# A change to a kernel

A Trainium2 kernel in raw Bass. Each change is traced through the code before it is run; then its result is given, and at the end why.

## The inputs

From the reference program:

~~~python
kernel_name = 'mk_gnn_preln_d2_gnn_r8_b7bef5'
~~~

The reference program's inputs, by name, type and shape:

~~~text
x: float32 [12500, 32]
src: int32 [200000]
dst: int32 [200000]
edge_attr_16: float32 [200000, 16]
L0_gnn_w1a: float32 [48, 96]
L0_gnn_b1a: float32 [96]
L0_gnn_w1b: float32 [96, 96]
L0_gnn_b1b: float32 [96]
L0_gnn_w2a: float32 [128, 48]
L0_gnn_b2a: float32 [48]
L0_gnn_w2b: float32 [48, 32]
L0_gnn_b2b: float32 [32]
~~~

## The kernel

This version passes the check below. Parts that the changes do not touch are left out, as marked.

~~~python
from contextlib import ExitStack
import concourse.bass as bass
from concourse import mybir
FP32 = mybir.dt.float32
BF16 = mybir.dt.bfloat16
FP16 = mybir.dt.float16
# ... lines 7 to 12 stand in the diff
P = 128
N = 12500
E = 200000
DN = 32
DE = 16
DI = DN + DE
DH = 2 * DI
STEPS = 10
ALPHA = 0.1
EPS = 1e-5
J = -(-N // P)
NP = P * J
NL = N - P * (J - 1)
G = 16
T = 1568
# ... lines 28 to 32 left out
ZB = 7
ZJ = J // ZB
ZW = ZJ * DN
SLOTS = 2
KC = 14
CHUNKS = J // KC
WD = 4
# ... lines 40 to 46 stand in the diff
    return tile.rearrange("p (j d) -> p j d", d=d)
def spread_over(column, d=DN):
    return column.unsqueeze(2).broadcast_to([P, J, d])
def row_vector(v):
# ... lines 51 to 56 left out
        self.keys = dram("edge_keys", (EP, 2))
        self.running = dram("running_sums", (P, TD, DH))
        self.counts = dram("edge_counts", ((J + SLOTS) // 2, P, CHUNKS, 2, KC, P), U8)
class Kept:
    def __init__(self, nc, ctx, dram, tag):
        self.tag, self.dram = tag, dram
        sb = lambda name, shape, dt=FP32: ctx.enter_context(nc.sbuf_tensor(f"{name}_{tag}", shape, dt))
        self.banks = ctx.enter_context(nc.psum_tensor(f"banks_{tag}", [P, 8, 512], FP32))
# ... lines 65 to 70 left out
        self.out_cap = sb("out_cap", [P, J])
        self.in_inv = sb("in_inv", [P, J])
        self.src_norm = sb("src_norm", [P, J])
        self.dst_norm = sb("dst_norm", [P, J])
        self.iota = sb("iota_row", [P, P])
        self.iota16 = sb("iota_row16", [P, P], BF16)
        self.ident = sb("identity", [P, P])
        self.zeros = sb("zeros", [P, 512])
# ... lines 79 to 87 left out
        sb = lambda name, shape, dt=FP32: ctx.enter_context(nc.sbuf_tensor(f"{name}_{tag}", shape, dt))
        self.src = sb("src_ends", [P, T + G], I32)
        self.dst = sb("dst_ends", [P, T], I32)
        self.src_part = sb("src_part", [P, T])
        self.src_place = sb("src_place", [P, T])
        self.dst_part = sb("dst_part", [P, T])
        self.dst_place = sb("dst_place", [P, T])
def setup(nc, b, edges, ins):
    with ExitStack() as ctx:
        sem = lambda name: ctx.enter_context(nc.semaphore(f"{name}_{b.tag}"))
        sb = lambda name, shape, dt=FP32: ctx.enter_context(nc.sbuf_tensor(f"{name}_{b.tag}", shape, dt))
        filled, loaded, iotas, ident_made, split = sem("filled"), sem("loaded"), sem("iotas"), sem("ident_made"), sem("split")
        zero_rows = sb("zero_rows", [P, (EP - E) * DE // 64])
        iota_i = sb("iota_int", [P, P], I32)
        low, high = sb("end_low", [P, T], I32), sb("end_high", [P, T], I32)
        block = ctx.enter_context(nc.Block())
# ... lines 104 to 129 left out
        def _(pool):
# ... lines 131 to 133 left out
            nc.gpsimd.affine_select(out=b.ident[:, :], in_=b.ident[:, :], compare_op=ALU.not_equal, fill=1.0,
                                    base=0, pattern=[[-1, P]], channel_multiplier=1).then_inc(ident_made, 1)
# ... lines 136 to 158 left out
def inverse_root(nc, dve, root, value, term, done, n):
    nc.vector.reciprocal(root, root).then_inc(done, 1)
    dve.wait_ge(done, n + 1)
    nc.vector.tensor_tensor(term, root, root, ALU.mult).then_inc(done, 1)
    dve.wait_ge(done, n + 2)
    nc.vector.tensor_tensor(term, term, value, ALU.mult).then_inc(done, 1)
    dve.wait_ge(done, n + 3)
    nc.vector.tensor_scalar(term, term, -0.5, 1.5, ALU.mult, ALU.add).then_inc(done, 1)
    dve.wait_ge(done, n + 4)
    nc.vector.tensor_tensor(root, root, term, ALU.mult).then_inc(done, 1)
    dve.wait_ge(done, n + 5)
def layer_norm_relu(nc, b, tag):
    tag = f"{tag}_{b.tag}"
    with ExitStack() as ctx:
        done = ctx.enter_context(nc.semaphore(f"ln_done_{tag}"))
        rooted = ctx.enter_context(nc.semaphore(f"ln_rooted_{tag}"))
        mean = ctx.enter_context(nc.sbuf_tensor(f"ln_mean_{tag}", [P, J], FP32))
        var = ctx.enter_context(nc.sbuf_tensor(f"ln_var_{tag}", [P, J], FP32))
        term = ctx.enter_context(nc.sbuf_tensor(f"ln_newton_{tag}", [P, J], FP32))
        square = ctx.enter_context(nc.sbuf_tensor(f"ln_square_{tag}", [P, J * DN], FP32))
        block = ctx.enter_context(nc.Block())
# ... lines 180 to 204 left out
def store_table(nc, b, tile):
    with nc.semaphore(f"table_stored_{b.tag}") as stored, nc.Block() as block:
# ... lines 207 to 210 left out
def degrees(nc, b, edges, sides):
    with ExitStack() as ctx:
        sem = lambda name: ctx.enter_context(nc.semaphore(f"{name}_{b.tag}"))
        sb = lambda name, shape, dt=FP32: ctx.enter_context(nc.sbuf_tensor(f"{name}_{b.tag}", shape, dt))
        hot, used, summed, normed, rooted, packed = (sem("hot_made"), sem("hot_used"), sem("deg_summed"), sem("deg_normed"),
                                                     sem("deg_rooted"), sem("ends_packed"))
        term = sb("deg_newton", [P, J])
        iota_wide = sb("iota_by_columns", [P, P, G], BF16)
        part16, place16 = sb("part16", [P, sides, T], BF16), sb("place16", [P, sides, T], BF16)
        part_hot, place_hot = sb("part_hot", [P, 2, sides, P, G], BF16), sb("place_hot", [P, 2, sides, J, G], BF16)
        count = b.banks
        block = ctx.enter_context(nc.Block())
# ... lines 223 to 272 left out
def edge_sums(nc, b, edges, agg_tile, messages, s, tiles, third=None):
    idx, rows, turn, msg, part_hot, spread, w_third = tiles
    sums, work = b.banks, b.banks[:, ZB, :]
# ... lines 276 to 322 left out
                        nc.vector.tensor_scalar(msg[:, r, :], work[:, 256:256 + DN], 0.0, None, ALU.max).then_inc(s["mix_read"], 1)
# ... lines 324 to 345 left out
            pe.sem_inc(s["mix_read"], 1)
# ... lines 347 to 369 left out
def node_mlp(nc, b, agg_tile):
    B, L = 2, 7
# ... lines 372 to 374 left out
        sem = lambda name: ctx.enter_context(nc.semaphore(f"mlp_{name}_{tag}"))
        staged, turned, turn_read, agg_mixed, agg_read, hidden, hidden_read, out_made, out_added, filled = (
            sem("staged"), sem("tiles_turned"), sem("tiles_turn_read"), sem("agg_mixed"), sem("agg_mix_read"),
            sem("hidden_made"), sem("hidden_read"), sem("out_made"), sem("out_added"), sem("mid_filled"))
        sb = lambda name, shape: ctx.enter_context(nc.sbuf_tensor(f"{name}_{tag}", shape, FP32))
# ... lines 380 to 382 left out
        block = ctx.enter_context(nc.Block())
# ... lines 384 to 481 left out
        sb = lambda name, shape, dt=FP32: ctx.enter_context(nc.sbuf_tensor(f"any_{name}", shape, dt))
        tiles = (sb("idx", [P, G], I32), sb("rows", [P, G, 64]), sb("turn", [P, P]), sb("msg", [P, 2, DN]),
                 sb("part_hot", [P, 2, P]), sb("spread", [P, 2, J * DN]), sb("w_third", [P, DN]))
# ... lines 485 to 528 left out
def store_result(nc, b, out):
    with nc.semaphore(f"result_added_{b.tag}") as added, nc.semaphore(f"result_stored_{b.tag}") as stored, nc.Block() as block:
# ... lines 531 to 539 left out
def prepare_sorted(nc, b, edges, ins, kept):
    same, cont, last_row, window_row, unsorted = kept
    with ExitStack() as ctx:
        sem = lambda name: ctx.enter_context(nc.semaphore(f"{name}_{b.tag}"))
        sb = lambda name, shape, dt=FP32: ctx.enter_context(nc.sbuf_tensor(f"{name}_{b.tag}", shape, dt))
        made, keyed, first_in, summed, counted, moved, tri = (
            sem("prep_made"), sem("keys_made"), sem("next_first_in"), sem("below_summed"), sem("prep_counted"),
            sem("keys_stored"), sem("triangle_made"))
        node = sb("dst_number", [P, T])
        keys = sb("keys", [P, T, 2])
        window = sb("dst_window", [P, T], I32)
        inner = sb("dst_in_window", [P, T], I32)
        window_f, inner_f = sb("dst_window_f", [P, T]), sb("dst_in_window_f", [P, T])
        next_i, next_f = sb("next_first_int", [P, 1], I32), sb("next_first", [P, 1])
        below, ones = sb("triangle", [P, P]), sb("ones", [P, P])
        column, through = sb("column_count", [P, J]), sb("columns_through", [P, J])
        start, last = sb("node_start", [P, J]), sb("node_last", [P, J])
        part, first_of = sb("last_part", [P, J]), sb("first_of_window", [P, WG])
        drop = sb("drop_any", [P, T])
        block = ctx.enter_context(nc.Block())
        @block.gpsimd
        def _(pool):
# ... lines 562 to 564 left out
            nc.gpsimd.affine_select(out=below[:, :], in_=below[:, :], compare_op=ALU.is_gt, fill=0.0, base=0,
                                    pattern=[[1, P]], channel_multiplier=-1).then_inc(tri, 1)
# ... lines 567 to 569 left out
            nc.gpsimd.affine_select(out=first_of[:, :], in_=first_of[:, :], compare_op=ALU.not_equal, fill=2.0, base=0,
                                    pattern=[[-WD, WG]], channel_multiplier=1).then_inc(tri, 1)
        @block.sync
        def _(sp):
            sp.wait_ge(made, 1)
# ... lines 575 to 578 left out
            sp.wait_ge(keyed, 2)
# ... lines 580 to 583 left out
        def _(dve):
            n = [0]
            def step(ins_):
                n[0] += 1
                ins_.then_inc(made, 1)
                dve.wait_ge(made, n[0])
            step(nc.vector.memset(next_i[:, :], NP))
# ... lines 591 to 597 stand in the diff
            step(nc.vector.tensor_tensor(drop[:, 1:T], node[:, 1:T], node[:, 0:T - 1], ALU.is_lt))
            step(nc.vector.tensor_tensor(drop[:, 0:1], next_f[:, :], node[:, T - 1:T], ALU.is_lt))
# ... lines 600 to 610 stand in the diff
            step(nc.vector.tensor_scalar(node[:, :], node[:, :], float(N), float(2 * NP * J), ALU.is_ge, ALU.mult))
            nc.vector.tensor_tensor(keys[:, :, 1:2], inner_f[:, :].unsqueeze(2), node[:, :].unsqueeze(2), ALU.add).then_inc(keyed, 1)
            dve.wait_ge(summed, 1)
            step(nc.vector.tensor_copy(column[:, :], b.banks[:, 1, 0:J]))
# ... lines 615 to 625 left out
            dve.wait_ge(summed, 2)
            step(nc.vector.tensor_copy(window_row[:, 0:J], b.banks[0:WG, 2, 0:J]))
            dve.wait_ge(keyed, 2)
        @block.tensor
        def _(pe):
            pe.wait_ge(tri, 6)
            nc.tensor.matmul(b.banks[:, 0, 0:J], below[:, :], b.in_deg[:, :], start=True, stop=True)
# ... lines 633 to 639 stand in the diff
        sem = lambda name: ctx.enter_context(nc.semaphore(f"{name}_{b.tag}"))
        sb = lambda name, shape, dt=FP32: ctx.enter_context(nc.sbuf_tensor(f"{name}_{b.tag}", shape, dt))
        gathered = [sem(f"gathered{s}") for s in range(SLOTS)]
        attrs_in = [sem(f"attrs_in{s}") for s in range(SLOTS)]
        keys_in = [sem(f"keys_in{s}") for s in range(SLOTS)]
        sums_out = [sem(f"sums_out{s}") for s in range(SLOTS)]
        counts_out = [sem(f"counts_out{s}") for s in range(SLOTS)]
# ... lines 647 to 655 stand in the diff
        idx = sb("idx", [P, SLOTS, G], I32)
# ... lines 657 to 666 stand in the diff
        part_hot = sb("window_src_hot", [P, 2, P, QW], BF16)
        iota_by_windows = sb("iota_by_windows", [P, P, QW], BF16)
# ... lines 669 to 687 stand in the diff
                    g = i * SLOTS + s
                    pool.wait_ge(turned, (g + 1) * Q)
                    pool.sem_inc(taken, 1)
                    pool.wait_ge(keys_turned, g + 1)
                    pool.sem_inc(taken, 1)
                    fetch_keys(1 - s, g + 1)
                    pool.wait_ge(indexed, g + 1)
                    pool.sem_inc(taken, 1)
                    for c in range(G):
                        pool.indirect_dma_start(out=rows[:, s, c, 0:DN], out_offset=None, in_=b.dram.table,
                                                in_offset=bass.IndirectOffsetOnAxis(ap=idx[:, s, c:c + 1], axis=0)) \
                            .then_inc(gathered[s], 16)
# ... lines 700 to 706 stand in the diff
                             sums[:, s, :, :]).then_inc(sums_out[s], 16)
                sp.dma_start(b.dram.counts[bass.ds(pair, 1), :, :, s, :, :].rearrange("a p k j c -> (a p) k (j c)"),
                             stage[:, s, :, :].rearrange("p (k j) c -> p k (j c)", k=CHUNKS)).then_inc(counts_out[s], 16)
            with sp.Fori(0, n_loops) as i:
                for s in range(SLOTS):
                    g = i * SLOTS + s
# ... lines 713 to 725 stand in the diff
                sp.wait_ge(sums_out[s], (n_loops + 1) * 16)
                sp.wait_ge(counts_out[s], (n_loops + 1) * 16)
        @block.vector
        def _(dve):
            nc.vector.memset(rows[:, :, :, DN:64], 0.0).then_inc(filled, 1)
# ... lines 731 to 814 stand in the diff
                    def relu_messages(q):
                        act.wait_ge(mixed, 2 * g * Q + 2 * (q + 1))
                        nc.scalar.activation(sums[:, s, q * QC:(q + 1) * QC, :].rearrange("p (k o) d -> p o k d", o=2),
                                             b.banks[:, M_BANK:M_BANK + 2, 0:QC // 2 * DH].rearrange("p o (k d) -> p o k d", d=DH),
                                             ACT.Relu).then_inc(mix_read, 1)
                    keep_turned(0)
                    relu_messages(0)
                    for r in range(WG // 2):
                        read_counts(r)
                        q, at = divmod(r, QW // 2)
                        if q < Q - 1 and at == 1:
# ... lines 826 to 834 stand in the diff
            pe.sem_inc(hot_used, SLOTS * (QW // 2))
            def turn_keys(s):
                for k in range(2):
                    last = nc.tensor.matmul(b.banks[:, M_BANK, KEYS_AT + k * WG:KEYS_AT + (k + 1) * WG], raw_keys[:, s, :, k],
# ... lines 839 to 844 left out
            pe.sem_inc(keys_turned, 1)
            pe.wait_ge(keys_in[0], 16)
            turn_keys(0)
            pe.sem_inc(turned, SLOTS * Q)
            with pe.Fori(0, n_loops) as i:
                for s in range(SLOTS):
                    g = i * SLOTS + s
# ... lines 852 to 861 stand in the diff
                            w = (2 * r + k) % QW
                            last = nc.tensor.matmul(b.banks[:, S_BANK, 0:WC], part_hot[:, m, :, w], place_hot[:, m, w, :],
                                                    start=False, stop=False, skip_group_check=True)
                        last.then_inc(hot_used, 1)
                    pe.wait_ge(gathered[s], (i + 1) * (G * 16))
                    pe.wait_ge(attrs_in[s], (i + 1) * 16)
                    def turn_rows(q):
                        for k in range(QC // 2):
                            c = q * QC + 2 * k
                            last = nc.tensor.transpose(b.banks[:, T_BANK, k * P:(k + 1) * P],
                                                       rows[:, s, c:c + 2, :].rearrange("p c d -> p (c d)"), b.ident[:, :])
                        last.then_inc(turned, 1)
                    def mix(q):
# ... lines 875 to 881 stand in the diff
                        for k in range(QC):
                            at = 64 * (k % 2)
                            last = nc.tensor.matmul(b.banks[:, M_BANK + k % 2, k // 2 * DH:(k // 2 + 1) * DH],
                                                    turn[at:at + DI + 1, q % 2, (k // 2) * P:(k // 2 + 1) * P],
# ... lines 886 to 890 left out
                    for r in range(WG // 2):
                        count(r)
                        q, at = divmod(r, QW // 2)
# ... lines 894 to 899 left out
def sums_of_nodes(nc, b, edges, agg_tile, cont, last_row, tail):
    C = 7
    with ExitStack() as ctx:
        sem = lambda name: ctx.enter_context(nc.semaphore(f"{name}_{b.tag}"))
        sb = lambda name, shape, dt=FP32: ctx.enter_context(nc.sbuf_tensor(f"{name}_{b.tag}", shape, dt))
# ... lines 905 to 911 left out
        block = ctx.enter_context(nc.Block())
# ... lines 913 to 929 left out
        def _(dve):
# ... lines 931 to 935 left out
            with dve.Fori(0, J // (C * SLOTS)) as i:
                for s in range(SLOTS):
                    g = i * SLOTS + s
                    dve.wait_ge(fetched[s], (i + 1) * (C * 16))
                    at = bass.ds(g * C, C)
# ... lines 941 to 943 left out
            for third in range(DH // DN):
# ... lines 945 to 951 left out
                for z in range(ZB):
                    to = agg[:, z * ZJ:(z + 1) * ZJ, third * DN:(third + 1) * DN]
                    nc.vector.tensor_tensor(to, to, b.banks[:, z, 0:ZW].rearrange("p (j d) -> p j d", d=DN),
                                            ALU.add).then_inc(added, 1)
# ... lines 956 to 965 left out
                last.then_inc(carried, 1)
SPLITS = 3
WF = SPLITS * DN
STRIPS = P // DN
# ... lines 970 to 977 stand in the diff
        chunk_in = [sem(f"chunk_in{k}") for k in range(CHUNKS)]
# ... lines 979 to 985 stand in the diff
        drain = sb("drained", [P, 2, TILES * P])
        stack = sb("stacked_identities", [P, DN])
        gain = sb("target_gain", [P, J])
        scaled, rest = sb("scaled", [P, TILES * DN]), sb("rest", [P, TILES * DN])
        block = ctx.enter_context(nc.Block())
        SWEEP, FOLD = (0, 1), (2, 3)
        steps2 = STEPS // 2
# ... lines 993 to 998 stand in the diff
                         b.dram.counts[SLOTS // 2, :, :, :, :, :].rearrange("p k a j c -> p (k a j c)")).then_inc(head_in, 16)
            with sp.Fori(0, STEPS) as t:
# ... lines 1001 to 1006 stand in the diff
                                     .rearrange("u p a j c -> p u (a j c)")).then_inc(chunk_in[k], 16)
            for k in range(CHUNKS):
                sp.wait_ge(chunk_in[k], STEPS * BLOCKS * 16)
        @block.gpsimd
        def _(pool):
# ... lines 1012 to 1018 stand in the diff
            def drain_block(parity, cols):
                nc.scalar.copy(drain[:, parity, 0:cols], b.banks[:, SWEEP[parity], 0:cols]).then_inc(drained, 1)
            act.sem_inc(drained, 1)
            act.wait_ge(started, 1)
            drain_block(0, HEAD * P)
            with act.Fori(0, STEPS) as t:
                with act.Fori(0, BLOCKS // 2) as mm:
                    for odd in (1, 0):
                        act.wait_ge(swept, (t * BLOCKS + mm * 2) * CHUNKS + (3 - odd) * CHUNKS)
                        act.wait_ge(folded, t * (BLOCKS + 1) + mm * 2 + (2 - odd))
                        drain_block(odd, TILES * P)
                act.wait_ge(started, t + 2)
                act.wait_ge(folded, (t + 1) * (BLOCKS + 1) + 1)
                drain_block(0, HEAD * P)
        @block.vector
        def _(dve):
# ... lines 1035 to 1046 left out
            def new_features(n, side, parity, at, tiles):
# ... lines 1048 to 1054 left out
                def step(ins_):
                    steps[0] += 1
                    ins_.then_inc(chain, 1)
                    dve.wait_ge(chain, n * CHAIN + steps[0])
                step(nc.vector.tensor_tensor(t1, got, spread(gain), ALU.mult))
                dve.sem_inc(folds_read, 1)
                step(nc.vector.scalar_tensor_tensor(out=f, in0=h, scalar=ALPHA, in1=t1, op0=ALU.mult, op1=ALU.add))
                step(nc.vector.tensor_tensor(t1, f, spread(b.src_norm), ALU.mult))
                for k in range(SPLITS):
                    part = parts[:, 1 - side, where, k * DN:(k + 1) * DN]
                    of, left = (t1, t2) if k % 2 == 0 else (t2, t1)
                    step(nc.vector.tensor_copy(part, of))
                    if k < SPLITS - 1:
# ... lines 1068 to 1079 stand in the diff
            def sweep_tile(bank, cols, side, j, matrix):
                for k in range(SPLITS):
                    term = j * SPLITS + k
                    at = DN * (term % STRIPS)
# ... lines 1084 to 1086 left out
            def fold(parity, tiles):
                for a in range(tiles):
                    last = nc.tensor.matmul(b.banks[:, FOLD[parity], a * DN:(a + 1) * DN],
                                            drain[:, parity, a * P:(a + 1) * P], stack[:, :], start=True, stop=True)
# ... lines 1091 to 1105 left out
            with pe.Fori(0, steps2) as tt:
                for side in range(2):
                    t = tt * 2 + side
                    with pe.Fori(0, BLOCKS // 2) as mm:
                        for odd in (1, 0):
                            u = 1 if odd else 0
                            n = t * (BLOCKS + 1) + mm * 2 + (1 - u)
                            for k in range(CHUNKS):
# ... lines 1114 to 1120 left out
                                if k == 0:
                                    pe.wait_ge(drained, n + 2)
                                    pe.wait_ge(folds_read, n + 1)
                                    pe.sem_inc(passed, 1)
                                    fold(1 - u, TILES)
                    last_n = t * (BLOCKS + 1) + BLOCKS
                    def known(n_block, side=side, last_n=last_n):
                        pe.wait_ge(fresh, last_n - BLOCKS + n_block + 1)
                        pe.sem_inc(passed, 1)
                    def last_fold(last_n=last_n):
                        pe.wait_ge(drained, last_n + 2)
                        pe.wait_ge(folds_read, last_n + 1)
                        pe.sem_inc(passed, 1)
                        fold(0, TILES)
# ... lines 1135 to 1161 stand in the diff
        edges = Edges(nc, ctx, "any")
        agg_tile = ctx.enter_context(nc.sbuf_tensor("agg_nodes_any", [P, J * (DH + 1)], FP32))
        setup(nc, b, edges, ins)
        degrees(nc, b, edges, 2)
        general_layers(nc, b, edges, agg_tile)
        store_result(nc, b, out)
# ... lines 1168 to 1192 stand in the diff
    with nc.sbuf_tensor("general_flag", [1, 1], I32) as flag:
        fast_way(nc, ins, out, dram, flag)
        bad = nc.values_load(flag[0:1, 0:1], min_val=0, max_val=1)
        with nc.If(bad > 0):
# ... lines 1197 to 1214 left out
~~~

## The check

Each version is built for the chip and then run in the instruction-level simulator with its race detector on. The run must end, and the outputs must be finite and agree with the reference within bounds. A version can fail by a data race, a semaphore race, a deadlock, NaN or inf, wrong values, a read of memory that it has not written, or a refusal by the build. The simulator fills memory that was never written with NaN and refuses most reads of bytes that still belong to an earlier tile.

## Change 1, to the kernel above

~~~diff
--- before.py
+++ after.py
@@ -7,6 +7,7 @@
 FP8 = mybir.dt.float8e3
 U8 = mybir.dt.uint8
 I32 = mybir.dt.int32
+U16 = mybir.dt.uint16
 ALU = mybir.AluOpType
 ACT = mybir.ActivationFunctionType
 AX = mybir.AxisListType
@@ -40,7 +41,11 @@
 WBITS = 2
 WINDOWS = NP // WD
 WG = P // WD
-WC = WD * J
+PAIRS = WD // 2
+WC = PAIRS * J
+HIGH = 256.0
+UNIT = 64.0
+COUNT_LIMIT = 16
 TD = T + SLOTS * G
 assert P == 1 << BITS and WD == 1 << WBITS and T == J * G and WC <= 512 and T % G == 0 and NP > N and EP >= E and J % ZB == 0 and ZW <= 512
 def per_node(tile, d=DN):
@@ -591,7 +596,7 @@
             step(nc.vector.scalar_tensor_tensor(out=node[:, :], in0=edges.dst_place[:, :], scalar=float(P),
                                                 in1=edges.dst_part[:, :], op0=ALU.mult, op1=ALU.add))
             step(nc.vector.memset(same[:, :], 0.0))
-            step(nc.vector.tensor_tensor(same[:, 1:T], node[:, 1:T], node[:, 0:T - 1], ALU.is_equal))
+            step(nc.vector.tensor_tensor(same[:, G + 1:G + T], node[:, 1:T], node[:, 0:T - 1], ALU.is_equal))
             dve.wait_ge(first_in, 32)
             step(nc.vector.tensor_copy(next_f[:, :], next_i[:, :]))
             step(nc.vector.tensor_tensor(cont[:, :], next_f[:, :], node[:, T - 1:T], ALU.is_equal))
@@ -600,11 +605,14 @@
             step(nc.vector.memset(unsorted[:, :], 0.0))
             step(nc.vector.tensor_reduce(unsorted[:, 0:1], drop[:, :], AX.X, ALU.max))
             step(nc.vector.tensor_scalar(window[:, :], edges.dst[:, :], WBITS, None, ALU.logical_shift_right))
-            step(nc.vector.tensor_scalar(inner[:, :], edges.dst[:, :], WD - 1, None, ALU.bitwise_and))
+            step(nc.vector.tensor_scalar(inner[:, :], edges.dst[:, :], 1, PAIRS - 1, ALU.logical_shift_right, ALU.bitwise_and))
             step(nc.vector.tensor_copy(window_f[:, :], window[:, :]))
             step(nc.vector.tensor_copy(inner_f[:, :], inner[:, :]))
-            nc.vector.tensor_copy(keys[:, :, 0:1], edges.src_part[:, :].unsqueeze(2)).then_inc(keyed, 1)
-            step(nc.vector.scalar_tensor_tensor(out=inner_f[:, :], in0=edges.src_place[:, :], scalar=float(WD),
+            step(nc.vector.tensor_scalar(inner[:, :], edges.dst[:, :], 1, None, ALU.bitwise_and))
+            step(nc.vector.tensor_copy(drop[:, :], inner[:, :]))
+            nc.vector.scalar_tensor_tensor(out=keys[:, :, 0:1], in0=drop[:, :].unsqueeze(2), scalar=float(P),
+                                           in1=edges.src_part[:, :].unsqueeze(2), op0=ALU.mult, op1=ALU.add).then_inc(keyed, 1)
+            step(nc.vector.scalar_tensor_tensor(out=inner_f[:, :], in0=edges.src_place[:, :], scalar=float(PAIRS),
                                                 in1=inner_f[:, :], op0=ALU.mult, op1=ALU.add))
             step(nc.vector.scalar_tensor_tensor(out=inner_f[:, :], in0=window_f[:, :], scalar=float(WC),
                                                 in1=inner_f[:, :], op0=ALU.mult, op1=ALU.add))
@@ -633,7 +641,7 @@
             nc.tensor.matmul(b.banks[:, 1, 0:J], ones[:, :], b.in_deg[:, :], start=True, stop=True).then_inc(summed, 1)
             pe.wait_ge(counted, 1)
             nc.tensor.matmul(b.banks[0:WG, 2, 0:J], first_of[:, :], start[:, :], start=True, stop=True).then_inc(summed, 1)
-def messages_and_counts(nc, b, edges, same, window_row, tail, tally):
+def messages_and_counts(nc, b, edges, same, window_row, tail, counted_edges):
     Q = 4
     QC, QW = G // Q, WG // Q
     with ExitStack() as ctx:
@@ -647,9 +655,8 @@
         indexed, taken, passed, turned, turn_read, mixed, mix_read, summed = (
             sem("indexed"), sem("rows_taken"), sem("passed"), sem("pairs_turned"), sem("pairs_read"), sem("mixed"),
             sem("mix_read"), sem("run_summed"))
-        first_done, tallied = sem("first_done"), sem("tallied")
-        stored = sb("stored_halves", [P, SLOTS, WG // 2])
-        first_act = sb("first_act", [P, 1], U8)
+        first_done = sem("first_done")
+        first_act = sb("first_act", [P, 1])
         hot, hot_used, counted, count_read, local_made, filled, keys_pointed, keys_turned, tailed, rooted, all_summed = (
             sem("window_hot"), sem("window_hot_used"), sem("window_counted"), sem("counts_read"), sem("keys_local"), sem("loop_filled"),
             sem("keys_pointed"), sem("keys_turned"), sem("tail_kept"), sem("out_rooted"), sem("all_summed"))
@@ -657,10 +664,14 @@
         rows = sb("rows", [P, SLOTS, G, 64])
         turn = sb("turn", [P, 2, 2 * P])
         sums = sb("run_sums", [P, SLOTS, G, DH])
+        carry = sb("last_run_sums", [P, DH])
         key_idx = sb("key_idx", [WG, SLOTS], I32)
         raw_keys = sb("raw_keys", [P, SLOTS, P, 2])
         keys = sb("window_keys", [P, SLOTS, WG], BF16)
         local = sb("local_keys", [P, SLOTS, WG])
+        odd, weight = sb("odd_target", [P, SLOTS, WG]), sb("target_weight", [P, SLOTS, WG])
+        window_at_i, window_at = sb("window_at_int", [P, WG], I32), sb("window_at", [P, WG])
+        out_int, out_low, out_high = sb("out_int", [P, WC], I32), sb("out_low", [P, WC]), sb("out_high", [P, WC])
         term = sb("out_newton", [P, J])
         base = sb("window_base", [P, 1])
         iota_i, iota_w = sb("iota_wide_int", [P, WC], I32), sb("iota_wide", [P, WC], FP16)
@@ -669,19 +680,22 @@
         place_hot = sb("window_place_hot", [P, 2, QW, WC], BF16)
         stage = sb("count_stage", [P, SLOTS, J, P], U8)
         block = ctx.enter_context(nc.Block())
-        T_BANK, S_BANK, M_BANK, C_BANK = 0, 1, 2, (4, 6)
+        T_BANK, S_BANK, M_BANK, C_BANK = 0, 1, 2, (4, 5, 6, 7)
         KEYS_AT = 400
         n_loops = J // SLOTS
+        KEY_STEPS, RUN_STEPS = 5, G + 1
+        FILLS = 12
         @block.gpsimd
         def _(pool):
             nc.gpsimd.iota(iota_i[:, :], pattern=[[1, WC]], base=0, channel_multiplier=0).then_inc(filled, 1)
+            nc.gpsimd.iota(window_at_i[:, :], pattern=[[WC, WG]], base=0, channel_multiplier=0).then_inc(filled, 1)
             def fetch_keys(s, g):
                 pool.wait_ge(keys_pointed, g + 1)
                 pool.sem_inc(taken, 1)
                 pool.indirect_dma_start(out=raw_keys[0:WG, s, :, :].rearrange("p e k -> p (e k)"), out_offset=None,
                                         in_=b.dram.keys.rearrange("e (k a) -> (e k) a", a=1),
                                         in_offset=bass.IndirectOffsetOnAxis(ap=key_idx[:, s:s + 1], axis=0)).then_inc(keys_in[s], 16)
-            pool.wait_ge(filled, 10)
+            pool.wait_ge(filled, FILLS)
             fetch_keys(0, 0)
             with pool.Fori(0, n_loops) as i:
                 for s in range(SLOTS):
@@ -700,7 +714,7 @@
         @block.sync
         def _(sp):
             attrs = b.dram.attrs.rearrange("(p t) d -> p t d", t=T)
-            sp.wait_ge(filled, 10)
+            sp.wait_ge(filled, FILLS)
             sp.wait_ge(b.attrs_copied, 32)
             def store(s, at, pair):
                 sp.dma_start(b.dram.running[:, bass.ds(at * G, G) if not isinstance(at, int) else slice(at * G, (at + 1) * G), :],
@@ -713,13 +727,13 @@
                     sp.wait_ge(turned, (g + 1) * Q)
                     sp.sem_inc(passed, 1)
                     sp.dma_start(rows[:, s, :, DN:DI], attrs[:, bass.ds(g * G, G), :]).then_inc(attrs_in[s], 16)
-                    sp.wait_ge(summed, g * G + G + 1)
+                    sp.wait_ge(summed, g * RUN_STEPS + 1)
                     sp.sem_inc(passed, 1)
                     sp.wait_ge(count_read, (g + 1) * (WG // 2))
                     sp.sem_inc(passed, 1)
                     store(s, g, i)
             for s in range(SLOTS):
-                sp.wait_ge(summed, SLOTS * G + J * G - (SLOTS - 1 - s) * G)
+                sp.wait_ge(summed, (J + s) * RUN_STEPS + 1)
                 sp.wait_ge(count_read, (SLOTS + J - (SLOTS - 1 - s)) * (WG // 2))
                 store(s, J + s, J // 2)
             for s in range(SLOTS):
@@ -731,84 +745,98 @@
             nc.vector.memset(sums[:, :, :, :], 0.0).then_inc(filled, 1)
             nc.vector.memset(stage[:, :, :, :], 0).then_inc(filled, 1)
             nc.vector.memset(base[:, :], 0.0).then_inc(filled, 1)
-            nc.vector.memset(stored[:, :, :], 0.0).then_inc(filled, 1)
+            nc.vector.memset(carry[:, :], 0.0).then_inc(filled, 1)
             nc.vector.memset(raw_keys[:, :, :, :], 0.0).then_inc(filled, 1)
-            dve.wait_ge(filled, 7)
+            dve.wait_ge(filled, 8)
+            nc.vector.tensor_copy(window_at[:, :], window_at_i[:, :]).then_inc(filled, 1)
             nc.vector.memset(rows[:, :, :, DI:DI + 1], 1.0).then_inc(filled, 1)
             nc.vector.tensor_copy(iota_w[:, :], iota_i[:, :]).then_inc(filled, 1)
             nc.vector.tensor_copy(iota_by_windows[:, :, :], b.iota16[:, :].unsqueeze(2).broadcast_to([P, P, QW])).then_inc(filled, 1)
-            dve.wait_ge(filled, 10)
+            dve.wait_ge(filled, FILLS)
             nc.vector.tensor_copy(idx[:, 0, :], edges.src[:, 0:G]).then_inc(indexed, 1)
             nc.vector.tensor_copy(key_idx[:, :], window_row[:, 0:SLOTS]).then_inc(keys_pointed, SLOTS)
             dve.sem_inc(hot, SLOTS * WG)
-            dve.sem_inc(summed, SLOTS * G)
+            dve.sem_inc(summed, 1)
+            def add_run(s, g, c):
+                if c == 0:
+                    dve.wait_ge(mix_read, g * Q + 1)
+                before = sums[:, s, c - 1, :] if c else carry[:, :]
+                at = bass.ds(g * G + c, 1) if not isinstance(g, int) else slice(g * G + c, g * G + c + 1)
+                dve.wait_ge(summed, g * RUN_STEPS + (c + 1))
+                nc.vector.scalar_tensor_tensor(out=sums[:, s, c, :], in0=before, scalar=same[:, at], in1=sums[:, s, c, :],
+                                               op0=ALU.mult, op1=ALU.add).then_inc(summed, 1)
+                if c == G - 1:
+                    dve.wait_ge(summed, g * RUN_STEPS + (G + 1))
+                    nc.vector.tensor_copy(carry[:, :], sums[:, s, c, :]).then_inc(summed, 1)
             with dve.Fori(0, n_loops) as i:
                 for s in range(SLOTS):
                     g = i * SLOTS + s
                     nc.vector.tensor_copy(idx[:, 1 - s, :], edges.src[:, bass.ds((g + 1) * G, G)]).then_inc(indexed, 1)
                     dve.wait_ge(keys_turned, g + 2)
                     nc.vector.tensor_copy(key_idx[:, s:s + 1], window_row[:, bass.ds(g + 2, 1)]).then_inc(keys_pointed, 1)
-                    nc.vector.tensor_copy(keys[:, s, :], b.banks[:, M_BANK, KEYS_AT:KEYS_AT + WG]).then_inc(local_made, 1)
-                    nc.vector.tensor_scalar(local[:, s, :], b.banks[:, M_BANK, KEYS_AT + WG:KEYS_AT + 2 * WG], base[:, :], None,
-                                            ALU.subtract).then_inc(local_made, 1)
-                    dve.wait_ge(local_made, g * 3 + 2)
+                    part_keys = b.banks[:, M_BANK, KEYS_AT:KEYS_AT + WG]
+                    nc.vector.tensor_scalar(odd[:, s, :], part_keys, float(P), None, ALU.is_ge).then_inc(local_made, 1)
+                    nc.vector.scalar_tensor_tensor(out=local[:, s, :], in0=b.banks[:, M_BANK, KEYS_AT + WG:KEYS_AT + 2 * WG],
+                                                   scalar=base[:, :], in1=window_at[:, :], op0=ALU.subtract,
+                                                   op1=ALU.subtract).then_inc(local_made, 1)
+                    dve.wait_ge(local_made, g * KEY_STEPS + 2)
+                    nc.vector.scalar_tensor_tensor(out=keys[:, s, :], in0=odd[:, s, :], scalar=float(-P), in1=part_keys,
+                                                   op0=ALU.mult, op1=ALU.add).then_inc(local_made, 1)
+                    nc.vector.tensor_scalar(weight[:, s, :], odd[:, s, :], HIGH - 1.0, 1.0, ALU.mult, ALU.add).then_inc(local_made, 1)
                     nc.vector.tensor_scalar(base[:, :], base[:, :], float(WG * WC), None, ALU.add).then_inc(local_made, 1)
+                    dve.wait_ge(local_made, (g + 1) * KEY_STEPS)
                     for q in range(Q):
                         dve.wait_ge(hot_used, g * (WG // 2) + (q + 1) * (QW // 2))
                         nc.vector.tensor_tensor(part_hot[:, q % 2, :, :], iota_by_windows[:, :, :],
                                                 keys[:, s, q * QW:(q + 1) * QW].unsqueeze(1).broadcast_to([P, P, QW]), ALU.is_equal)
                         for w in range(QW):
                             k = q * QW + w
-                            nc.vector.tensor_scalar(place_hot[:, q % 2, w, :], iota_w[:, :], float(k * WC), local[:, s, k:k + 1],
-                                                    ALU.add, ALU.is_equal).then_inc(hot, 1)
-                            if q == 0 or (q > 1 and w < QW - QC):
-                                continue
-                            c = q * QC + w - (QW - QC)
-                            if c % QC == 0:
-                                dve.wait_ge(mix_read, g * Q + (c // QC + 2))
-                            before = sums[:, s, c - 1, :] if c else sums[:, 1 - s, G - 1, :]
-                            dve.wait_ge(summed, g * G + (SLOTS * G + c))
-                            nc.vector.scalar_tensor_tensor(out=sums[:, s, c, :], in0=before, scalar=same[:, bass.ds(g * G + c, 1)],
-                                                           in1=sums[:, s, c, :], op0=ALU.mult, op1=ALU.add).then_inc(summed, 1)
-            dve.wait_ge(summed, SLOTS * G + T)
-            nc.vector.tensor_copy(tail[:, :], sums[:, SLOTS - 1, G - 1, :]).then_inc(tailed, 1)
+                            nc.vector.tensor_scalar(place_hot[:, q % 2, w, :], iota_w[:, :], local[:, s, k:k + 1],
+                                                    weight[:, s, k:k + 1], ALU.is_equal, ALU.mult).then_inc(hot, 1)
+                            if q == 1 or (q > 1 and w >= QW - QC):
+                                add_run(1 - s, g, w if q == 1 else q * QC + w - (QW - QC))
+            for c in range(G):
+                add_run(SLOTS - 1, J, c)
+            dve.wait_ge(summed, (J + 1) * RUN_STEPS + 1)
+            nc.vector.tensor_copy(tail[:, :], carry[:, :]).then_inc(tailed, 1)
             dve.wait_ge(all_summed, 1)
-            nc.vector.tensor_reduce(b.src_norm[:, :], b.banks[:, S_BANK, 0:WC].rearrange("p (j d) -> p j d", d=WD), AX.X,
-                                    ALU.add).then_inc(tailed, 1)
+            nc.vector.tensor_copy(out_int[:, :], b.banks[:, S_BANK, 0:WC]).then_inc(tailed, 1)
             dve.wait_ge(tailed, 2)
+            nc.vector.tensor_scalar(iota_i[:, :], out_int[:, :], int(HIGH) - 1, None, ALU.bitwise_and).then_inc(tailed, 1)
+            nc.vector.tensor_scalar(out_int[:, :], out_int[:, :], 8, None, ALU.logical_shift_right).then_inc(tailed, 1)
+            dve.wait_ge(tailed, 4)
+            nc.vector.tensor_copy(out_low[:, :], iota_i[:, :]).then_inc(tailed, 1)
+            nc.vector.tensor_copy(out_high[:, :], out_int[:, :]).then_inc(tailed, 1)
+            dve.wait_ge(tailed, 6)
+            nc.vector.tensor_tensor(out_low[:, :], out_low[:, :], out_high[:, :], ALU.add).then_inc(tailed, 1)
+            dve.wait_ge(tailed, 7)
+            nc.vector.tensor_reduce(b.src_norm[:, :], out_low[:, :].rearrange("p (j d) -> p j d", d=PAIRS), AX.X, ALU.add).then_inc(tailed, 1)
+            nc.vector.tensor_reduce(counted_edges[:, :], out_low[:, :], AX.X, ALU.add).then_inc(tailed, 1)
+            dve.wait_ge(tailed, 9)
             nc.vector.tensor_scalar(b.out_cap[:, :], b.src_norm[:, :], 1.0, None, ALU.max).then_inc(tailed, 1)
             dve.wait_ge(rooted, 1)
-            inverse_root(nc, dve, b.src_norm[:, :], b.out_cap[:, :], term[:, :], tailed, 3)
+            inverse_root(nc, dve, b.src_norm[:, :], b.out_cap[:, :], term[:, :], tailed, 10)
         @block.scalar
         def _(act):
-            act.wait_ge(filled, 10)
+            act.wait_ge(filled, FILLS)
             act.sem_inc(turn_read, 1)
             act.sem_inc(mix_read, 1)
             act.sem_inc(count_read, SLOTS * (WG // 2))
-            def keep_stored(s, at):
-                act.wait_ge(count_read, (at + 1) * (WG // 2))
-                to = bass.ds(at * (WG // 2), WG // 2) if not isinstance(at, int) else slice(at * (WG // 2), (at + 1) * (WG // 2))
-                nc.scalar.copy(tally[:, to], stored[:, s, :]).then_inc(tallied, 1)
-                act.wait_ge(tallied, at + 1)
             with act.Fori(0, n_loops) as i:
-                nc.scalar.activation(first_act[:, :].bitcast(FP8), b.zeros[:, 0:1], ACT.Copy, scale=0.5, saturate=True) \
-                    .then_inc(first_done, 1)
+                nc.scalar.activation(first_act[:, :], b.zeros[:, 0:1], ACT.Relu).then_inc(first_done, 1)
                 act.wait_ge(first_done, i + 1)
                 act.sem_inc(passed, 1)
                 for s in range(SLOTS):
                     g = i * SLOTS + s
                     def read_counts(r):
-                        at = C_BANK[r % 2]
                         act.wait_ge(counted, g * (WG // 2) + (r + 1))
                         act.sem_inc(passed, 1)
-                        to = stage[:, s, :, 2 * r * WD:(2 * r + 2) * WD].bitcast(FP8).rearrange("p j (w d) -> p w j d", d=WD)
-                        of = b.banks[:, at:at + 2, 0:WC].rearrange("p w (j d) -> p w j d", d=WD)
-                        nc.scalar.activation(to, of, ACT.Copy, scale=0.5, saturate=True,
-                                             accum_out=stored[:, s, r:r + 1]).then_inc(count_read, 1)
+                        to = stage[:, s, :, 2 * r * WD:(2 * r + 2) * WD].bitcast(U16).rearrange("p j (w a) -> p w j a", a=PAIRS)
+                        of = b.banks[:, C_BANK[r % 4], 0:2 * WC].rearrange("p (w j a) -> p w j a", w=2, a=PAIRS)
+                        nc.scalar.copy(to, of).then_inc(count_read, 1)
                     act.wait_ge(counts_out[s], (i + 1) * 16)
                     act.wait_ge(sums_out[s], (i + 1) * 16)
                     act.sem_inc(passed, 1)
-                    keep_stored(s, g)
                     def keep_turned(q):
                         act.wait_ge(turned, SLOTS * Q + g * Q + (q + 1))
                         nc.scalar.copy(turn[:, q % 2, :], b.banks[:, T_BANK, 0:2 * P]).then_inc(turn_read, 1)
@@ -826,9 +854,7 @@
                             keep_turned(q + 1)
                         if q < Q - 1 and at == 2:
                             relu_messages(q + 1)
-            for s in range(SLOTS):
-                keep_stored(s, J + s)
-            act.wait_ge(tailed, 3)
+            act.wait_ge(tailed, 10)
             nc.scalar.sqrt(b.src_norm[:, :], b.out_cap[:, :]).then_inc(rooted, 1)
         @block.tensor
         def _(pe):
@@ -852,10 +878,10 @@
                     def count(r):
                         m = (r // (QW // 2)) % 2
                         pe.wait_ge(hot, SLOTS * WG + g * WG + 2 * (r + 1))
-                        pe.wait_ge(count_read, g * (WG // 2) + (r + WG - 1))
+                        pe.wait_ge(count_read, g * (WG // 2) + (r + WG - 3))
                         for k in range(2):
                             w = (2 * r + k) % QW
-                            last = nc.tensor.matmul(b.banks[:, C_BANK[r % 2] + k, 0:WC], part_hot[:, m, :, w],
+                            last = nc.tensor.matmul(b.banks[:, C_BANK[r % 4], k * WC:(k + 1) * WC], part_hot[:, m, :, w],
                                                     place_hot[:, m, w, :], start=True, stop=True)
                         last.then_inc(counted, 1)
                         for k in range(2):
@@ -875,7 +901,7 @@
                         pe.wait_ge(turn_read, g * Q + (q + 2))
                         pe.wait_ge(mix_read, g * Q + (q + 1))
                         if q == 0:
-                            pe.wait_ge(local_made, g * 3 + 2)
+                            pe.wait_ge(local_made, g * KEY_STEPS + 4)
                         if q == Q - 1:
                             pe.wait_ge(keys_in[1 - s], (i + (1 + s)) * 16)
                             turn_keys(1 - s)
@@ -970,8 +996,11 @@
 TILES = 4
 HEAD = J % TILES
 BLOCKS = J // TILES
+SHARE = (TILES * KC * P // 4 - 2) // STEPS + 2
+HEAD_SHARE = (HEAD * J * P // 4 - 2) // STEPS + 2
+assert (SHARE - 2) * STEPS + 2 == TILES * KC * P // 4 and (HEAD_SHARE - 2) * STEPS + 2 == HEAD * J * P // 4
 assert HEAD == 2 and BLOCKS % 2 == 0 and J % KC == 0
-def propagate(nc, b):
+def propagate(nc, b, seen):
     with ExitStack() as ctx:
         sem = lambda name: ctx.enter_context(nc.semaphore(f"{name}_{b.tag}"))
         sb = lambda name, shape, dt=FP32: ctx.enter_context(nc.sbuf_tensor(f"{name}_{b.tag}", shape, dt))
@@ -979,7 +1008,7 @@
         head_in, prepared, started, swept, drained, folded, fresh, passed, chain, stacked = (
             sem("head_in"), sem("prop_prepared"), sem("prop_started"), sem("chunk_used"), sem("block_drained"),
             sem("block_folded"), sem("parts_fresh"), sem("sweep_passed"), sem("fresh_chain"), sem("stack_made"))
-        folds_read = sem("folds_read")
+        folds_read, checked, head_checked = sem("folds_read"), sem("chunk_checked"), sem("head_checked")
         parts = sb("feature_parts", [P, 2, J, WF], BF16)
         head = sb("head_counts", [P, CHUNKS, HEAD, KC, P], U8)
         ring = sb("count_ring", [P, CHUNKS, TILES, KC, P], U8)
@@ -993,6 +1022,7 @@
         CHAIN = 2 + 2 * SPLITS
         BASE = 3
         TERMS = J * SPLITS
+        assert seen.shape[1] == CHUNKS * SHARE + HEAD_SHARE
         @block.sync
         def _(sp):
             sp.dma_start(head[:, :, :, :, :].rearrange("p k a j c -> p (k a j c)"),
@@ -1001,6 +1031,7 @@
                 with sp.Fori(0, BLOCKS) as m:
                     for k in range(CHUNKS):
                         sp.wait_ge(swept, t * (BLOCKS * CHUNKS) + m * CHUNKS + (k + 1))
+                        sp.wait_ge(checked, t * (BLOCKS * CHUNKS) + m * CHUNKS + (k + 1))
                         sp.sem_inc(passed, 1)
                         sp.dma_start(ring[:, k, :, :, :].rearrange("p (u a) j c -> p u (a j c)", a=2),
                                      b.dram.counts[bass.ds(m * (TILES // 2) + (SLOTS + HEAD) // 2, TILES // 2), :, k, :, :, :]
@@ -1012,7 +1043,7 @@
             nc.gpsimd.memset(stack[:, :], 0.0).then_inc(stacked, 1)
             for k in range(STRIPS):
                 pool.wait_ge(stacked, k + 1)
-                nc.gpsimd.affine_select(out=stack[:, :], in_=stack[:, :], compare_op=ALU.not_equal, fill=2.0,
+                nc.gpsimd.affine_select(out=stack[:, :], in_=stack[:, :], compare_op=ALU.not_equal, fill=UNIT,
                                         base=-k * DN, pattern=[[-1, DN]], channel_multiplier=1).then_inc(stacked, 1)
         @block.scalar
         def _(act):
@@ -1068,12 +1099,30 @@
                         step(nc.vector.tensor_tensor(left, of, part, ALU.subtract))
                 assert steps[0] == CHAIN
                 dve.sem_inc(fresh, 1)
+            nc.vector.memset(seen[:, :], 0).then_inc(head_checked, 1)
+            dve.sem_inc(checked, CHUNKS)
+            dve.wait_ge(head_in, 16)
+            def check_head(t):
+                dve.wait_ge(head_checked, t + 1)
+                mine = seen[:, CHUNKS * SHARE:CHUNKS * SHARE + HEAD_SHARE]
+                words = head[:, :, :, :, :].rearrange("p k a j c -> p (k a j c)").bitcast(I32)
+                nc.vector.tensor_tensor(mine, mine, words[:, bass.ds(t * (HEAD_SHARE - 2), HEAD_SHARE)], ALU.bitwise_or) \
+                    .then_inc(head_checked, 1)
+            def check_chunk(t, m, k):
+                dve.wait_ge(chunk_in[k], (t * BLOCKS + m + 1) * 16)
+                dve.wait_ge(checked, t * (BLOCKS * CHUNKS) + m * CHUNKS + (k + 1))
+                mine = seen[:, k * SHARE:(k + 1) * SHARE]
+                words = ring[:, k, :, :, :].rearrange("p u j c -> p (u j c)").bitcast(I32)
+                nc.vector.tensor_tensor(mine, mine, words[:, bass.ds(t * (SHARE - 2), SHARE)], ALU.bitwise_or).then_inc(checked, 1)
             with dve.Fori(0, steps2) as tt:
                 for side in range(2):
+                    check_head(tt * 2 + side)
                     n = (tt * 2 + side) * (BLOCKS + 1)
                     new_features(n, side, 0, slice(0, HEAD), HEAD)
                     with dve.Fori(0, BLOCKS // 2) as mm:
                         for odd in (1, 0):
+                            for k in range(CHUNKS):
+                                check_chunk(tt * 2 + side, mm * 2 + (1 - odd), k)
                             new_features(n + (mm * 2 + (2 - odd)), side, odd, mm * (2 * TILES) + (HEAD + (1 - odd) * TILES), TILES)
         @block.tensor
         def _(pe):
@@ -1135,27 +1184,37 @@
                     pe.wait_ge(drained, last_n + 2)
                     pe.sem_inc(passed, 1)
                     head_block(1 - side, known, {KC: last_fold}).then_inc(started, 1)
-def needs_general(nc, b, tally, unsorted, flag):
+def needs_general(nc, b, counted_edges, seen, unsorted, flag):
     with nc.semaphore("flag_made") as made, nc.semaphore("flag_turned") as turned, \
-            nc.sbuf_tensor("bad_rows", [P, 4], FP32) as bad, nc.Block() as block:
+            nc.sbuf_tensor("bad_rows", [P, 4], FP32) as bad, nc.sbuf_tensor("seen_over", list(seen.shape), FP32) as over, \
+            nc.Block() as block:
         @block.vector
         def _(dve):
-            nc.vector.tensor_reduce(bad[:, 0:1], tally[:, :], AX.X, ALU.add).then_inc(made, 1)
+            high_bits = 0x01010101 * (256 - COUNT_LIMIT) - (1 << 32)
+            nc.vector.tensor_scalar(seen[:, :], seen[:, :], high_bits, None, ALU.bitwise_and).then_inc(made, 1)
+            dve.wait_ge(made, 1)
+            nc.vector.tensor_copy(over[:, :], seen[:, :]).then_inc(made, 1)
+            dve.wait_ge(made, 2)
+            nc.vector.tensor_scalar(over[:, :], over[:, :], 0.0, None, ALU.not_equal).then_inc(made, 1)
+            dve.wait_ge(made, 3)
+            nc.vector.tensor_reduce(bad[:, 0:1], over[:, :], AX.X, ALU.max).then_inc(made, 1)
+            dve.wait_ge(made, 4)
+            nc.vector.tensor_tensor(bad[:, 0:1], bad[:, 0:1], unsorted[:, :], ALU.max).then_inc(made, 1)
             dve.wait_ge(turned, 1)
             nc.vector.tensor_reduce(bad[0:1, 1:2], b.banks[0:1, 0, 0:P], AX.X, ALU.max).then_inc(made, 1)
             nc.vector.tensor_reduce(bad[0:1, 2:3], b.banks[0:1, 1, 0:P], AX.X, ALU.add).then_inc(made, 1)
-            dve.wait_ge(made, 3)
-            nc.vector.tensor_scalar(bad[0:1, 2:3], bad[0:1, 2:3], 0.5 * E, None, ALU.not_equal).then_inc(made, 1)
-            dve.wait_ge(made, 4)
+            dve.wait_ge(made, 7)
+            nc.vector.tensor_scalar(bad[0:1, 2:3], bad[0:1, 2:3], float(E), None, ALU.not_equal).then_inc(made, 1)
+            dve.wait_ge(made, 8)
             nc.vector.tensor_tensor(bad[0:1, 1:2], bad[0:1, 1:2], bad[0:1, 2:3], ALU.max).then_inc(made, 1)
-            dve.wait_ge(made, 5)
+            dve.wait_ge(made, 9)
             nc.vector.tensor_copy(flag[:, :], bad[0:1, 1:2]).then_inc(made, 1)
-            dve.wait_ge(made, 6)
+            dve.wait_ge(made, 10)
         @block.tensor
         def _(pe):
-            pe.wait_ge(made, 1)
-            nc.tensor.matmul(b.banks[0:1, 0, 0:P], unsorted[:, :], b.ident[:, :], start=True, stop=True)
-            nc.tensor.matmul(b.banks[0:1, 1, 0:P], bad[:, 0:1], b.ident[:, :], start=True, stop=True).then_inc(turned, 1)
+            pe.wait_ge(made, 5)
+            nc.tensor.matmul(b.banks[0:1, 0, 0:P], bad[:, 0:1], b.ident[:, :], start=True, stop=True)
+            nc.tensor.matmul(b.banks[0:1, 1, 0:P], counted_edges[:, :], b.ident[:, :], start=True, stop=True).then_inc(turned, 1)
 def general_way(nc, ins, out, dram):
     with ExitStack() as ctx:
         b = Kept(nc, ctx, dram, "any")
@@ -1168,25 +1227,26 @@
 def fast_way(nc, ins, out, dram, flag):
     with ExitStack() as ctx:
         b = Kept(nc, ctx, dram, "fast")
-        tally = ctx.enter_context(nc.sbuf_tensor("stored_counts", [P, (J + SLOTS) * (WG // 2)], FP32))
+        counted_edges = ctx.enter_context(nc.sbuf_tensor("counted_edges", [P, 1], FP32))
+        seen = ctx.enter_context(nc.sbuf_tensor("seen_counts", [P, CHUNKS * SHARE + HEAD_SHARE], I32))
         unsorted = ctx.enter_context(nc.sbuf_tensor("unsorted", [P, 1], FP32))
         with ExitStack() as edge_ctx:
             sb = lambda name, shape: edge_ctx.enter_context(nc.sbuf_tensor(name, shape, FP32))
             edges = Edges(nc, edge_ctx, "fast")
-            same, cont, last_row, tail = sb("same_target", [P, T]), sb("run_goes_on", [P, 1]), sb("last_row", [P, J]), sb("last_sums", [P, DH])
+            same, cont, last_row, tail = sb("same_target", [P, G + T]), sb("run_goes_on", [P, 1]), sb("last_row", [P, J]), sb("last_sums", [P, DH])
             window_row = edge_ctx.enter_context(nc.sbuf_tensor("window_row", [WG, J + SLOTS], I32))
             setup(nc, b, edges, ins)
             degrees(nc, b, edges, 1)
             layer_norm_relu(nc, b, "in")
             store_table(nc, b, b.h)
             prepare_sorted(nc, b, edges, ins, (same, cont, last_row, window_row, unsorted))
-            messages_and_counts(nc, b, edges, same, window_row, tail, tally)
+            messages_and_counts(nc, b, edges, same, window_row, tail, counted_edges)
             agg_tile = sb("agg_nodes_fast", [P, J * (DH + 1)])
             sums_of_nodes(nc, b, edges, agg_tile, cont, last_row, tail)
             node_mlp(nc, b, agg_tile)
         layer_norm_relu(nc, b, "mid")
-        propagate(nc, b)
-        needs_general(nc, b, tally, unsorted, flag)
+        propagate(nc, b, seen)
+        needs_general(nc, b, counted_edges, seen, unsorted, flag)
         store_result(nc, b, out)
 def program(nc, ins, out):
     dram = Dram(nc)
~~~

### Trace

Step 1. Hunks in order.
- U16; PAIRS=2, WC=196, HIGH=256, UNIT=64, COUNT_LIMIT=16.
- prepare_sorted: `same` shifted by G; key column 0 becomes part + 128·odd, column 1 uses PAIRS; `drop` is reused.
- messages_and_counts: `tally`/`stored` go; `carry`, `odd`, `weight`, `window_at`, `out_*` arrive. C_BANK is (4,5,6,7), KEY_STEPS=5, RUN_STEPS=17, FILLS=12. Run sums move one group later (`add_run`). Counts leave as U16; the tail splits bytes.
- PE waits: count_read, local_made.
- propagate: `seen`, `checked`, `head_checked`, stack fill 64.
- needs_general: new flag chain. fast_way: new buffers.

Step 2. Fill counts. Pool gives 2; DVE memsets rows, sums, stage, base, carry, raw_keys give 6, so `dve.wait_ge(filled, 8)` fits. Four more make 12 = FILLS. `window_at` is written after both iotas. Closed.

Step 3. Count encoding. Column 0 reaches 255, `odd` is part≥128, and `keys` removes 128, so BF16 holds 0..127. `place_hot` is (iota==local)·(1 or 256), exact in BF16. `local` subtracts base and k·196, giving 0..195 on a match; FP16 iota is exact there. Stage bytes 8r..8r+7 viewed as U16 are (w,a), low byte the even target. Raw byte m<16 as a 3-exponent, 4-mantissa float is subnormal m/64, and the stack multiplies by 64. Bytes of 16 or more are caught by mask 0xF0. Low sums past 255 shift weight from 1 to 256 and fail the comparison with E. Values close.

Step 4. Count banks. Two windows use 392 of 512 columns. Global count n reuses bank n%4, so read n-4 must be complete. With 32 seeded, that is 32+n-3 = g·16+r+29, and `r + WG - 3` is r+29. Each start=True clears bits only; neither window accumulates. No conflict here.

Step 5. Run sums. `summed` starts at 1, with 17 per iteration. Iteration g, c=0 waits 17g+1; c=15 then the carry copy finish at 17(g+1)+1. c order: q=1 gives 0..7, q=2 gives 8..11, q=3 gives 12..15. Group g-1 uses `same` columns g·16+c, matching the shift; g=0 meets zeros. The last group uses columns 1568..1583 of 1584. SP at g waits 17g+1, so group g-2 is finished before its store; ACT waits that store before overwriting. SP final waits 98·17+1 and 99·17+1 are both reached.

Step 6. What did the removed block order? The old code, at q=3, c=12, executed `dve.wait_ge(mix_read, g * Q + (c // QC + 2))` = 4g+5, meaning relu 3 of group g was complete before DVE entered group g+1. Now `dve.wait_ge(mix_read, g * Q + 1)` sits in add_run at q==1 of iteration g, after that iteration's opening. Two opening accesses must be retested.

Step 7. Opening access one: `idx[:, 1 - s, :]` overwrites the index list of group g-1. Are those gathers complete? PE waits `gathered[s]` before group g-1's first count, and DVE's q=3 wait in g-1 needs hot_used (g-1)·16+16. The seed is 8, so counts through r=7 of g-1 are complete. Ordered by that wait.

Step 8. Opening access two: `part_keys = b.banks[:, M_BANK, KEYS_AT:...]` and the WG columns behind it, read by three DVE instructions in bank 2 after only `keys_turned` g+2. PE at q==Q-1 of group g-1 issues `turn_keys(1 - s)` and then, behind it, mix(3) matmuls into `M_BANK + k % 2`, bank 2 columns 0..191. ACT's relu_messages(3) then reads bank 2 too. For g=1: keys_turned 3 signals turn_keys(1) in group 0; its increment lies in left-out lines, but turn_keys comes before the mix matmuls. DVE may then read bank 2, columns 400..463, while PE writes and ACT reads columns 0..191.

Step 9. Does any other wait order it? DVE's hot_used covers counts through r=7 of group 0. ACT places relu(3) at r=10, so mix(3) may come later than r=7; PE's exact place is left out. `summed` and `local_made` are DVE's own. The earlier mix_read wait in iteration 0 is 1, the seed. `local_made, g * KEY_STEPS + 4` holds back only mix(0) of group g, after the reads; it does not hold mix(3) of g-1. So nothing printed orders the two. The PSUM page of the Trainium skill states that two engines on one bank and quadrant collide even at disjoint columns, reads against reads included. In time, DVE still has q=3 one-hots to build, so actual overlap may be rare; the order itself is missing from g=1 to 97.

Step 10. local_made arithmetic: 2 before keys/weight, 5 before place_hot; PE's 4 covers all three PSUM reads. Each of those instructions has one PSUM tensor. Good.

Step 11. Tail. tailed: 1 tail, 2 out_int, 3 and 4 mask and shift, 5 and 6 copies, 7 add, 8 and 9 reductions, 10 out_cap; ACT waits 10, inverse_root starts at 10. The in-place shift follows a read of out_int on the same in-order engine; the VectorE page's start-after-drain rule covers write-after-read.

Step 12. propagate. SHARE=181: 9·179+181=1792. HEAD_SHARE=629: 9·627+629=6272. `checked` is seeded 7; SP's wait idx+1 means check idx-7 is done, so the ring slot is free. DVE's chunk_in wait for block m needs sweeps and checks of m-1, which precede it; the fold of m-1 happens at k=0 of m, whose chunk 0 is already released. No cycle. The `seen` memset precedes via head_checked 1.

Step 13. needs_general: 5 before PE, 6 and 7 reductions, 8, 9, 10. Matches. Space: tally 6400 B goes, seen 7584 B comes; place_hot falls by 6272 B. Small.

Step 14. Values, counts and deadlock close. The outstanding fault is bank 2: key reads of group g against mix(3) and relu(3) of g-1, whose ordering left with the moved mix_read wait. If the detector judges PSUM by bank and by ordering, it should report it early, around g=1; disjoint columns and timing leave some room for a pass.

Verdict before the run: it fails with a data race (chance of passing: 42 in 100).

### Result

The version failed with a data race.

~~~text
PsumBankConflict: PSUM bank conflict (core 0): DVE READ(banks_fast) and the earlier PE WRITE(banks_fast) both use PSUM bank 2, partitions 0-31, and nothing orders them: the earlier instruction is PE instruction #1646 and engine DVE is only synchronized with PE instructions through #1643.
Prior Instruction I-1697 :  PE Matmult out=[dt.float32@banks_fast_set+1120:[[4096, 128], [1, 96]]] in=[dt.float32@w1a_b1a_fast_set:[[96, 49], [1, 96]], dt.float32@turn_fast_set+384:[[512, 49], [1, 128]]] start_tensor_calc=True stop_tensor_calc=True tile_size=(64, 128) tile_position=(0, 0)  update:S[mixed_fast]++1
Current Instruction I-951 : DVE TensorScalarPtr out=[dt.float32@odd_target_fast_set+32:[[64, 128], [1, 32]]] in=[dt.float32@banks_fast_set+1424:[[4096, 128], [1, 32]], 128] op0=AluOpType.is_ge reverse0=False op1=AluOpType.bypass reverse1=False apply_transpose=False is_tensor_scalar_addr=False is_scalar_tensor_tensor=False is_tensor_tensor_scan=False negate_second_output=False  update:S[keys_local_fast]++1
~~~

## Trying a fix

Steps 8 and 9 found this. PE #1646 is mix's k=2 matmul (bank 2, offset 1120); the DVE read at 1424 is `part_keys` for `s` 1, synchronized only through #1643. The opening needs `mix_read` at g*Q+1; the `add_run` wait comes too late.

~~~diff
--- before.py
+++ after.py
@@ -772,4 +772,5 @@
                 for s in range(SLOTS):
                     g = i * SLOTS + s
+                    dve.wait_ge(mix_read, g * Q + 1)
                     nc.vector.tensor_copy(idx[:, 1 - s, :], edges.src[:, bass.ds((g + 1) * G, G)]).then_inc(indexed, 1)
                     dve.wait_ge(keys_turned, g + 2)
~~~

With the seed of 1, g*Q+1 means every relu through group g-1 is complete, so PE's writes and ACT's reads of bank 2 precede the key reads; `local_made` holds back mix(0). Group 0 passes on the seed. Relu 3 needs only one-hots already issued and an earlier store, so no cycle appears. The main remaining risk is a second fault, in the tail's in-place shift, the propagate checks or the flag chain, none of which the failed run is shown to have reached. Chance of passing: 80 in 100.

The patched version passed the check.

The pass confirms that the wait for relu 3 of group g-1 orders the key reads; it was not run on a chip. It cures the fault. Standing above the `idx` copy, it also holds that copy, giving up its overlap with relu 3; after `keys_turned` would do. "Relu 3 needs only" is false: `pe.wait_ge(keys_in[1 - s], (i + (1 + s)) * 16)` and the `gathered` and `attrs_in` waits precede it too.

## Why change 1 failed

The rule, from the PSUM page of the Trainium skill, is that two engines must be ordered on one bank and quadrant, even at different columns.

Before the change, `dve.wait_ge(mix_read, g * Q + (c // QC + 2))` at c=12 gave that order before DVE left the group.

On a chip the results could be wrong: the PSUM page reports an error status and mostly wrong data for colliding reads. Whether timing makes them meet is not run.

The trace in hindsight. Steps 6 and 8 decided it: the moved wait, recounted as 4g+5 before and 4g+1 now, leaves the reads of bank 2 behind `keys_turned` alone.

Step 11 is false where it says "start-after-drain rule covers write-after-read". The VectorE page says a next op that is not held starts earlier, and the mask and the shift start in the same quadrant, so that rule does not cover it. The patched version has those lines too.

Step 8 rested on left-out lines for the increment of `keys_turned`, and step 9 for where PE calls `mix(3)`. The message settles that the write came after what DVE had waited for. The guess in step 9 that overlap "may be rare" stays open.

To carry over. When a change moves a wait later in a loop, list every access that the wait ordered at its old place, including reads of other columns of the same PSUM bank at the head of the next iteration.
